# Token-selector image sums for images 4 to 15 moved from a GpSimd folding tree to ScalarE copies with an accumulator output

A Trainium2 kernel in raw Bass, reviewed for correctness before it was run.

## The reference

~~~python
import numpy as np
import jax
import jax.numpy as jnp
def _softmax(x, axis=-1):
    return jax.nn.softmax(x, axis=axis)
def _gelu(x):
    return jax.nn.gelu(x, approximate=True)
def _silu(x):
    return jax.nn.silu(x)
def _sigmoid(x):
    return jax.nn.sigmoid(x)
def _layernorm(x, axis=-1, eps=1e-05):
    m = jnp.mean(x, axis=axis, keepdims=True)
    v = jnp.var(x, axis=axis, keepdims=True)
    return (x - m) / jnp.sqrt(v + eps)
def _scatter_add(tgt, idx, src, axis=0):
    return tgt.at[idx].add(src)
def _segment_sum(src, seg, n):
    return jax.ops.segment_sum(src, seg, n)
kernel_name = 'mk_vit_tower_d1_tok_img1024_r4_126472'
def setup_inputs(seed: int=0):
    np.random.seed(seed)
    _w = jnp.asarray
    def _rec_inputs():
        import jax
        import jax.numpy as jnp
        _rk = jax.random.key(seed)
        x = -7.10856e-05 + 0.999911 * jax.random.normal(jax.random.fold_in(_rk, 1), (16, 4, 128, 256), jnp.float32)
        return x
    x = _rec_inputs()
    def _L0_tok_setup():
        import jax, jax.numpy as jnp
        import numpy as np
        NUM_GROUPS = 4
        IN_CHANNELS = 128
        HIDDEN = IN_CHANNELS // 4
        key = jax.random.key(seed)
        ks = jax.random.split(key, 5)
        B, G, C, D = (32, NUM_GROUPS, IN_CHANNELS, 256)
        x = jax.random.normal(ks[0], (B, G, C, D), dtype=jnp.float32)
        w1 = jax.random.normal(ks[1], (HIDDEN, C), dtype=jnp.float32) / np.sqrt(C)
        b1 = jnp.zeros((HIDDEN,), dtype=jnp.float32)
        w2 = jax.random.normal(ks[2], (C * G, HIDDEN), dtype=jnp.float32) / np.sqrt(HIDDEN)
        b2 = jnp.zeros((C * G,), dtype=jnp.float32)
        return {'x': x, 'w1': w1, 'b1': b1, 'w2': w2, 'b2': b2}
    _L0_tok_all = _L0_tok_setup()
    _L0_tok_in = {k: v for k, v in _L0_tok_all.items() if k in ('w1', 'b1', 'w2', 'b2')}
    del _L0_tok_all
    def _L0_attn_setup():
        import math
        import jax, jax.numpy as jnp
        import numpy as np
        B, S, D_MODEL, H = (2, 512, 256, 16)
        HEAD_DIM = D_MODEL // H
        NUM_BUCKETS = 32
        MAX_DISTANCE = 128
        SCALING = HEAD_DIM ** (-0.5)
        def _relative_position_bucket(relative_position, num_buckets=NUM_BUCKETS, max_distance=MAX_DISTANCE):
            num_buckets = num_buckets // 2
            relative_buckets = (relative_position > 0).astype(jnp.int32) * num_buckets
            relative_position = jnp.abs(relative_position)
            max_exact = num_buckets // 2
            is_small = relative_position < max_exact
            rp_f = jnp.maximum(relative_position, 1).astype(jnp.float32)
            rel_if_large = max_exact + (jnp.log(rp_f / max_exact) / math.log(max_distance / max_exact) * (num_buckets - max_exact)).astype(jnp.int32)
            rel_if_large = jnp.minimum(rel_if_large, num_buckets - 1)
            relative_buckets = relative_buckets + jnp.where(is_small, relative_position, rel_if_large)
            return relative_buckets
        def compute_bias(rel_emb, q_len, k_len):
            context_position = jnp.arange(q_len)[:, None]
            memory_position = jnp.arange(k_len)[None, :]
            relative_position = memory_position - context_position
            buckets = _relative_position_bucket(relative_position)
            values = rel_emb[buckets]
            return jnp.transpose(values, (2, 0, 1))[None]
        key = jax.random.key(seed)
        ks = jax.random.split(key, 6)
        inp = {'hidden_states': jax.random.normal(ks[0], (B, S, D_MODEL), jnp.float32), 'Wq': jax.random.normal(ks[1], (D_MODEL, D_MODEL), jnp.float32) * D_MODEL ** (-0.5), 'Wk': jax.random.normal(ks[2], (D_MODEL, D_MODEL), jnp.float32) * D_MODEL ** (-0.5), 'Wv': jax.random.normal(ks[3], (D_MODEL, D_MODEL), jnp.float32) * D_MODEL ** (-0.5), 'Wo': jax.random.normal(ks[4], (D_MODEL, D_MODEL), jnp.float32) * D_MODEL ** (-0.5), 'rel_emb': jax.random.normal(ks[5], (NUM_BUCKETS, H), jnp.float32)}
        return inp
    _L0_attn_all = _L0_attn_setup()
    _L0_attn_in = {k: v for k, v in _L0_attn_all.items() if k in ('Wq', 'Wk', 'Wv', 'Wo', 'rel_emb')}
    del _L0_attn_all
    def _L0_ffn_setup():
        import jax, jax.numpy as jnp
        import numpy as np
        B, T, D, H, E, K = (2, 512, 256, 1024, 8, 2)
        EPS = 1e-12
        def moe_forward(x, Wg, bg, W1, b1, W2, b2):
            gates = jax.nn.softmax(x @ Wg + bg, axis=-1)
            _, top_idx = jax.lax.top_k(gates, K)
            mask = jax.nn.one_hot(top_idx, E, dtype=gates.dtype).sum(axis=-2)
            g = gates * mask
            g = g / jnp.maximum(jnp.sum(jnp.abs(g), axis=-1, keepdims=True), EPS)
            h = jnp.einsum('btd,edh->bteh', x, W1) + b1[None, None]
            h = jax.nn.gelu(h, approximate=False)
            eo = jnp.einsum('bteh,ehd->bted', h, W2) + b2[None, None]
            return jnp.einsum('bte,bted->btd', g, eo)
        key = jax.random.key(seed)
        ks = jax.random.split(key, 8)
        s_d = 1.0 / np.sqrt(D)
        s_h = 1.0 / np.sqrt(H)
        return {'x': jax.random.normal(ks[0], (B, T, D), dtype=jnp.float32), 'Wg': jax.random.uniform(ks[1], (D, E), jnp.float32, -s_d, s_d), 'bg': jax.random.uniform(ks[2], (E,), jnp.float32, -s_d, s_d), 'W1': jax.random.uniform(ks[3], (E, D, H), jnp.float32, -s_d, s_d), 'b1': jax.random.uniform(ks[4], (E, H), jnp.float32, -s_d, s_d), 'W2': jax.random.uniform(ks[5], (E, H, D), jnp.float32, -s_h, s_h), 'b2': jax.random.uniform(ks[6], (E, D), jnp.float32, -s_h, s_h)}
    _L0_ffn_all = _L0_ffn_setup()
    _L0_ffn_in = {k: v for k, v in _L0_ffn_all.items() if k in ('Wg', 'bg', 'W1', 'b1', 'W2', 'b2')}
    del _L0_ffn_all
    return {'x': x, 'L0_tok_w1': _L0_tok_in['w1'], 'L0_tok_b1': _L0_tok_in['b1'], 'L0_tok_w2': _L0_tok_in['w2'], 'L0_tok_b2': _L0_tok_in['b2'], 'L0_attn_Wq': _L0_attn_in['Wq'], 'L0_attn_Wk': _L0_attn_in['Wk'], 'L0_attn_Wv': _L0_attn_in['Wv'], 'L0_attn_Wo': _L0_attn_in['Wo'], 'L0_attn_rel_emb': _L0_attn_in['rel_emb'], 'L0_ffn_Wg': _L0_ffn_in['Wg'], 'L0_ffn_bg': _L0_ffn_in['bg'], 'L0_ffn_W1': _L0_ffn_in['W1'], 'L0_ffn_b1': _L0_ffn_in['b1'], 'L0_ffn_W2': _L0_ffn_in['W2'], 'L0_ffn_b2': _L0_ffn_in['b2']}
def reference(x, L0_tok_w1, L0_tok_b1, L0_tok_w2, L0_tok_b2, L0_attn_Wq, L0_attn_Wk, L0_attn_Wv, L0_attn_Wo, L0_attn_rel_emb, L0_ffn_Wg, L0_ffn_bg, L0_ffn_W1, L0_ffn_b1, L0_ffn_W2, L0_ffn_b2):
    import jax
    import jax.numpy as jnp
    def _L0_tok_ref(x, w1, b1, w2, b2):
        import jax, jax.numpy as jnp
        import numpy as np
        NUM_GROUPS = 4
        IN_CHANNELS = 128
        HIDDEN = IN_CHANNELS // 4
        B, G, C, D = x.shape
        w = x.sum(axis=1).mean(axis=2)
        h = jax.nn.gelu(w @ w1.T + b1)
        w = h @ w2.T + b2
        w = w.reshape(B, C, G).transpose(2, 0, 1)
        w = jax.nn.softmax(w, axis=0)
        out = jnp.einsum('bgcd,gbc->bcd', x, w)
        return out
    def _L0_attn_ref(hidden_states, Wq, Wk, Wv, Wo, rel_emb):
        import math
        import jax, jax.numpy as jnp
        import numpy as np
        B, S, D_MODEL, H = (2, 512, 256, 16)
        HEAD_DIM = D_MODEL // H
        NUM_BUCKETS = 32
        MAX_DISTANCE = 128
        SCALING = HEAD_DIM ** (-0.5)
        def _relative_position_bucket(relative_position, num_buckets=NUM_BUCKETS, max_distance=MAX_DISTANCE):
            num_buckets = num_buckets // 2
            relative_buckets = (relative_position > 0).astype(jnp.int32) * num_buckets
            relative_position = jnp.abs(relative_position)
            max_exact = num_buckets // 2
            is_small = relative_position < max_exact
            rp_f = jnp.maximum(relative_position, 1).astype(jnp.float32)
            rel_if_large = max_exact + (jnp.log(rp_f / max_exact) / math.log(max_distance / max_exact) * (num_buckets - max_exact)).astype(jnp.int32)
            rel_if_large = jnp.minimum(rel_if_large, num_buckets - 1)
            relative_buckets = relative_buckets + jnp.where(is_small, relative_position, rel_if_large)
            return relative_buckets
        def compute_bias(rel_emb, q_len, k_len):
            context_position = jnp.arange(q_len)[:, None]
            memory_position = jnp.arange(k_len)[None, :]
            relative_position = memory_position - context_position
            buckets = _relative_position_bucket(relative_position)
            values = rel_emb[buckets]
            return jnp.transpose(values, (2, 0, 1))[None]
        b, s, _ = hidden_states.shape
        def shape(x):
            return x.reshape(b, s, H, HEAD_DIM).transpose(0, 2, 1, 3)
        q = shape(hidden_states @ Wq.T)
        k = shape(hidden_states @ Wk.T)
        v = shape(hidden_states @ Wv.T)
        position_bias = compute_bias(rel_emb, s, s)
        scores = jnp.einsum('bhqd,bhkd->bhqk', q, k) * SCALING + position_bias
        attn = jax.nn.softmax(scores, axis=-1)
        ctx = jnp.einsum('bhqk,bhkd->bhqd', attn, v)
        ctx = ctx.transpose(0, 2, 1, 3).reshape(b, s, D_MODEL)
        return ctx @ Wo.T
    def _L0_ffn_ref(x, Wg, bg, W1, b1, W2, b2):
        import jax, jax.numpy as jnp
        import numpy as np
        B, T, D, H, E, K = (2, 512, 256, 1024, 8, 2)
        EPS = 1e-12
        def moe_forward(x, Wg, bg, W1, b1, W2, b2):
            gates = jax.nn.softmax(x @ Wg + bg, axis=-1)
            _, top_idx = jax.lax.top_k(gates, K)
            mask = jax.nn.one_hot(top_idx, E, dtype=gates.dtype).sum(axis=-2)
            g = gates * mask
            g = g / jnp.maximum(jnp.sum(jnp.abs(g), axis=-1, keepdims=True), EPS)
            h = jnp.einsum('btd,edh->bteh', x, W1) + b1[None, None]
            h = jax.nn.gelu(h, approximate=False)
            eo = jnp.einsum('bteh,ehd->bted', h, W2) + b2[None, None]
            return jnp.einsum('bte,bted->btd', g, eo)
        return moe_forward(x, Wg, bg, W1, b1, W2, b2)
    h = _L0_tok_ref(x, L0_tok_w1, L0_tok_b1, L0_tok_w2, L0_tok_b2)
    h = h + _L0_attn_ref(_layernorm(h, axis=-1), L0_attn_Wq, L0_attn_Wk, L0_attn_Wv, L0_attn_Wo, L0_attn_rel_emb)
    h = h + _L0_ffn_ref(_layernorm(h, axis=-1), L0_ffn_Wg, L0_ffn_bg, L0_ffn_W1, L0_ffn_b1, L0_ffn_W2, L0_ffn_b2)
    return h
_drawn_inputs = setup_inputs
def setup_inputs(seed=0):
    import zlib
    import numpy as np
    out = dict(_drawn_inputs(seed))
    spreads = {'L0_tok_b1': (0.0, 0.1), 'L0_tok_b2': (0.0, 0.1)}
    factors = {'L0_ffn_b1': 3.409}
    for name, (base, spread) in spreads.items():
        noise = np.random.default_rng([zlib.crc32(name.encode()), seed]).standard_normal(out[name].shape)
        drawn = base * np.exp(spread * noise) if base else spread * noise
        out[name] = jnp.asarray(drawn.astype(out[name].dtype))
    for name, factor in factors.items():
        out[name] = (out[name] * factor).astype(out[name].dtype)
    return out
~~~

## The kernel before

This version passed the check below.

Parts that the change does not touch are left out, as marked.

~~~python
from contextlib import ExitStack
import numpy as np
import concourse.bass as bass
from concourse import mybir
F32 = mybir.dt.float32
I32 = mybir.dt.int32
ALU = mybir.AluOpType
ACT = mybir.ActivationFunctionType
AX = mybir.AxisListType
P = 128
B, G, S, D = 16, 4, 128, 256
DC = D // P
HEADS, HD = 16, 16
HPC = P // HD
CH = 4
NCH = HEADS // CH
TOKH = 32
E, H, TOPK = 8, 1024, 2
HC = H // P
BUCKETS, MAX_DIST = 32, 128
LN_EPS = 1e-5
GATE_EPS = 1e-12
NG = 4
N_TOK = B * S
SLOTS = N_TOK * TOPK
TILES = SLOTS // P + E - 1
REGION = N_TOK + P
LROWS = (E * REGION + P) // P
FOLD = 16
META = 4
HIGHEST = 3.0e38
def relative_buckets():
    r = np.arange(-(S - 1), S)
    half, exact = BUCKETS // 2, BUCKETS // 4
    far = np.maximum(np.abs(r), 1).astype(np.float32) / np.float32(exact)
    far = np.log(far) / np.float32(np.log(MAX_DIST / exact)) * np.float32(half - exact)
    far = np.minimum(exact + far.astype(np.int32), half - 1)
    bucket = np.where(r > 0, half, 0) + np.where(np.abs(r) < exact, np.abs(r), far)
    return (np.arange(BUCKETS)[:, None] == bucket[None, :]).astype(np.float32)
def vit_layer_kernel(nc, x, tok_w1, tok_b1, tok_w2, tok_b2, Wq, Wk, Wv, Wo, rel_emb,
                     Wg, bg, W1, b1, W2, b2, out):
    rel_hot = nc.inline_tensor(relative_buckets(), "rel_hot").ap()
    NREL = 2 * S - 1
    rel_dram = nc.dram_tensor("rel_dram", [HEADS, NREL + 1], F32)
    xn_dram = nc.dram_tensor("xn_dram", [N_TOK, D], F32)
    meta_dram = nc.dram_tensor("meta_dram", [E * REGION + P, META], F32)
    sum_dram = nc.dram_tensor("sum_dram", [N_TOK + P, D], F32)
    with ExitStack() as ctx:
        def sb(name, shape, dt=F32):
            return ctx.enter_context(nc.sbuf_tensor(name, shape, dt))
        def ps(name):
            return ctx.enter_context(nc.psum_tensor(name, [P, 512], F32))
        def sem(name):
            return ctx.enter_context(nc.semaphore(name))
        w1s = sb("w1s", [P, E * DC * H])
        xw2 = sb("xw2", [P, B * G * D])
        x_v = xw2[:, :].rearrange("p (b g d) -> p b g d", b=B, g=G)
        h_all = sb("h_all", [P, B * D])
        relb = sb("relb", [P, HEADS * S])
# ... lines 60 to 106 left out
        tok_now = sb("tok_now", [P, 1], I32)
        dst_now = sb("dst_now", [P, 1], I32)
        w_raw = [prob[i // 2][:, (i % 2) * DC * D:(i % 2 + 1) * DC * D] for i in range(4)]
        tok_w2_raw = prob[0][:, 2 * DC * D:2 * DC * D + G * TOKH]
        tok_w1_raw = prob[0][0:TOKH, 2 * DC * D + G * TOKH:2 * DC * D + G * TOKH + P]
        b1_raw = prob[1][0:E * HC, 2 * DC * D:2 * DC * D + P]
        rel_hot_s = prob[1][0:BUCKETS, 2 * DC * D + P:2 * DC * D + P + NREL]
        rel_emb_s = prob[1][0:BUCKETS, 3 * DC * D:3 * DC * D + HEADS]
        rel_rows = prob[1][0:HEADS, 3 * DC * D + HEADS:3 * DC * D + HEADS + NREL]
        rel_mirror = kbd
        mirror = xn1[:, 0:P]
        sel = w1s[:, (E - 1) * DC * H:E * DC * H]
        w2T_tok = sel[0:TOKH, 0:G * P]
        w1T_tok = sel[:, 512:512 + TOKH]
        tl, te = sel[:, 576:576 + G * B], sel[:, 640:640 + G * B]
        xsum, tmx, tsm, trc = (sel[:, 704 + i * B:704 + (i + 1) * B] for i in range(4))
        tokh = sel[0:TOKH, 768:768 + B]
        padrecs = sel[:, 800:800 + LROWS * META]
        fold = w1s[:, (E - 2) * DC * H:(E - 1) * DC * H]
        folded = sel[:, 1540:1540 + B * FOLD]
        pad_slot = sel[:, 1400:1400 + LROWS].bitcast(I32)
        hpre = prob[0][:, 0:H]
        hT = prob[0][:, H:2 * H]
        xs = prob[1][:, 0:D]
        xsT = prob[1][:, D:2 * D]
        ysum = prob[1][:, 2 * D:3 * D]
        yout = prob[1][:, 3 * D:4 * D]
        metas = kbd[:, 0:TILES * META]
        c_ge, c_gt, c_w = (kbd[0:1, 256 + i * TILES * E:][:, 0:n] for i, n in enumerate(
            (TILES * E, TILES * E, E * E)))
        c_e, c_pass, c_in, c_ok, c_row = (kbd[0:1, 1280 + i * TILES:1280 + (i + 1) * TILES] for i in range(5))
        tile_no = kbd[0:1, 1536:1536 + TILES]
        incl = kbd[0:1, 1600:1600 + E * E]
        psS = [ps("psS0"), ps("psS1")]
        psP = [ps("psP0"), ps("psP1")]
        psQK = ps("psQK")
        psVO = ps("psVO")
        psCX = ps("psCX")
        psG = ps("psG")
        LGC, RKC = DC * S, DC * S + E
        x_in = [sem(f"x_in{i}") for i in range(B // NG)]
        small_in, relemb_in = sem("small_in"), sem("relemb_in")
        relrow_out = sem("relrow_out")
        rel_in = sem("rel_in")
        w1_in = sem("w1_in")
        w2_in = sem("w2_in")
        b2_in = sem("b2_in")
        gp_const = sem("gp_const")
        gp_late = sem("gp_late")
        waited = {e: sem(f"waited_{n}") for e, n in ((nc.vector.engine, "dve"), (nc.gpsimd.engine, "pool"),
                                                    (nc.scalar.engine, "act"))}
        dv_const = sem("dv_const")
        setup_ps = sem("setup_ps")
        setup_sb = sem("setup_sb")
        rel_ps = sem("rel_ps")
        rel_sb = sem("rel_sb")
        xsum_ok, xpart, xpart_ok = sem("xsum_ok"), sem("xpart"), sem("xpart_ok")
        tokh_ps, tokh_sb = sem("tokh_ps"), sem("tokh_sb")
        tl_ps, tl_step, te_sb = sem("tl_ps"), sem("tl_step"), sem("te_sb")
        tok_first = sem("tok_first")
        tok_acc = sem("tok_acc")
        ln1, ln1_pow = sem("ln1"), sem("ln1_pow")
        cxT_ps, cxT_sb = sem("cxT_ps"), sem("cxT_sb")
        qk_ps, v_ps = sem("qk_ps"), sem("v_ps")
        qk_sb, v_sb = sem("qk_sb"), sem("v_sb")
        k_sb = [sem("k_sb0"), sem("k_sb1")]
        s_ps, s_min, s_exp, s_rcp = (sem(n) for n in ("s_ps", "s_min", "s_exp", "s_rcp"))
        pT_ps, pT_sb, pv_ps = sem("pT_ps"), sem("pT_sb"), sem("pv_ps")
        ctx_ok, o_ps, h2_sb = sem("ctx_ok"), sem("o_ps"), sem("h2_sb")
        ln2, ln2_pow, xn2_out, h_out = sem("ln2"), sem("ln2_pow"), sem("xn2_out"), sem("h_out")
        x2T_ps, x2T_sb, lg_ps, lg_sb = sem("x2T_ps"), sem("x2T_sb"), sem("lg_ps"), sem("lg_sb")
        gate_step, gate_exp, gate_exp_in = sem("gate_step"), sem("gate_exp"), sem("gate_exp_in")
        recs_out = sem("recs_out")
        rank_ps, pos_ok, scat = sem("rank_ps"), sem("pos_ok"), sem("scat")
        cnt_ps, cnt_step, tables_ok = sem("cnt_ps"), sem("cnt_step"), sem("tables_ok")
# ... lines 182 to 190 left out
        GATE_N = 28
        PICKS_AT = 22
        def hcol(b, n=1):
            return h_all[:, bass.ds(b * D, n * D)]
        def chunks(t, n, w):
            return t.rearrange("p (n w) -> p n w", n=n, w=w)
        def over(t, n):
# ... lines 198 to 202 left out
        def mask_keys(eng, b, c):
# ... lines 204 to 206 left out
            eng.tensor_tensor(
                chunks(kbd[:, c * HPC * S:(c + 1) * HPC * S], HPC, S),
                under(qkT[:, (DC + c) * S:(DC + c + 1) * S], HPC), over(hmask[:, :], S), ALU.mult) \
                .then_inc(k_sb[c], 1)
        def own_wait(eng):
            eng.sem_inc(waited[eng.engine], 1)
        def part(t, a, b):
            return t.rearrange("p (g b) -> p g b", g=G)[:, :, a:b]
        block = ctx.enter_context(nc.Block())
        @block.sync
        def _(sp):
            for t, w in enumerate((Wq, Wk, Wv, Wo)):
                sp.dma_start(chunks(w_raw[t], DC, D), w.rearrange("(c p) i -> p c i", p=P)) \
                    .then_inc(small_in, 16)
            for b in range(B):
                if b == NG:
                    sp.wait_ge(relrow_out, 16)
                sp.dma_start(x_v[:, b], x[b].rearrange("g c d -> c g d")).then_inc(x_in[b // NG], 16)
            w1_v = w1s[:, :].rearrange("p (e c h) -> p e c h", e=E, c=DC)
            for e in range(E):
                if e == E - 2:
                    sp.wait_ge(xpart_ok, B // NG - 1)
                if e == E - 1:
                    sp.wait_ge(tl_step, 12)
                    sp.wait_ge(pad_out, 16)
                sp.dma_start(w1_v[:, e], W1[e].rearrange("(c p) h -> p c h", p=P)).then_inc(w1_in, 16)
            w2_e = xw2[:, :].rearrange("p (e c d) -> p e c d", e=E, c=HC)
            def store_xn2(b):
                sp.wait_ge(ln2, LN2_N * (b + 1))
                sp.dma_start(xn_dram.ap()[bass.ds(b * S, S), :], xn2[:, :]).then_inc(xn2_out, 16)
                sp.dma_start(sum_dram.ap()[bass.ds(b * S, S), :], hcol(b)).then_inc(h_out, 16)
            with sp.Fori(0, E) as e:
                sp.wait_ge(tok_acc, (G - 1) * (2 * e + 2))
                sp.dma_start(w2_e[:, bass.ds(e, 1)], W2[bass.ds(e, 1)].rearrange(
                    "e (c p) d -> p e c d", p=P)).then_inc(w2_in, 16)
                for u in range(2):
                    store_xn2(2 * e + u)
            sp.dma_start(sum_dram.ap()[N_TOK:N_TOK + P, :], hcol(B - 1)).then_inc(h_out, 16)
            sp.wait_ge(s_min, NCH * B)
            sp.dma_start(relb[:, 0:E * D], b2.rearrange("e d -> (e d)").partition_broadcast(P)) \
                .then_inc(b2_in, 16)
            sp.wait_ge(tables_ok, 1)
            sp.wait_ge(scat, 16 * TOPK * B)
            def load_records(j):
                row = sp.value_load(tile_row[0:1, bass.ds(j, 1)], min_val=0, max_val=E * REGION)
                sp.dma_start(metas[:, bass.ds(j * META, META)],
                             meta_dram.ap()[bass.ds(row, P), :]).then_inc(metas_in, 16)
            load_records(0)
            with sp.Fori(1, TILES) as j:
                sp.wait_ge(metas_in, 16 * j)
                load_records(j)
            sp.wait_ge(y_scat, 16 * TILES)
            out_v = out.rearrange("b p d -> (b p) d")
            rows_ = N_TOK // 4
            for i in range(4):
                sp.dma_start(out_v[i * rows_:(i + 1) * rows_, :],
                             sum_dram.ap()[i * rows_:(i + 1) * rows_, :]).then_inc(fin_out, 16)
            sp.wait_ge(fin_out, 16 * 4)
        @block.gpsimd
        def _(pool):
# ... lines 267 to 311 left out
                pool.wait_ge(scat, 16 * NG * TOPK * (g + 1))
                pool.sem_inc(recs_out, 1)
            def step(i, front=True, late=True, nxt=True, batch=None, half=0):
                if nxt:
                    rstd_of(0, ln1, LN1_N * (i + 1) + 3, ln1_pow)
                if front and later(i, 2):
                    mask_keys(pool, i, 1)
                if late:
                    rstd_of(1, ln2, LN2_N * (i - 2) + 3, ln2_pow)
                if batch is not None:
                    scatter_records(batch, half * NG, (half + 1) * NG)
                    if half == TOPK - 1:
                        records_out(batch)
            def group(g, last=False):
                step(g * NG + 6)
                step(g * NG + 7, nxt=not last)
                step(g * NG + 8, front=not last, nxt=not last, batch=g, half=0)
                step(g * NG + 9, front=not last, nxt=not last, batch=g, half=1)
            fold_steps = [0]
            def fold_images(n):
                pool.wait_ge(x_in[n], 16 * NG)
                if n > 1:
                    pool.wait_ge(xpart_ok, n - 1)
                src, w = chunks(xw2[:, n * NG * G * D:(n + 1) * NG * G * D], NG, G * D), G * D // 2
                part_sums = chunks(fold, NG, w)
                while w >= FOLD:
                    dst = part_sums[:, :, 0:w] if w > FOLD else chunks(folded, B, FOLD)[:, n * NG:(n + 1) * NG]
                    i = pool.tensor_tensor(dst, src[:, :, 0:w], src[:, :, w:2 * w], ALU.add)
                    if w > FOLD:
                        i.then_inc(xpart, 1)
                        fold_steps[0] += 1
                        pool.wait_ge(xpart, fold_steps[0])
                        src = part_sums
                    w //= 2
                i.then_inc(xpart_ok, 1)
            fold_images(1)
            rstd_of(0, ln1, 3, ln1_pow)
            fold_images(2)
            step(0, late=False)
            fold_images(3)
            for i in range(1, NG + 2):
                step(i, late=i > 1)
            with pool.Fori(0, B // NG - 2) as g:
                group(g)
            group(B // NG - 2, last=True)
            pool.wait_ge(s_ps, NCH * B)
            pool.iota(tile_no, pattern=[[1, TILES]], base=0, channel_multiplier=0,
                      allow_small_or_imprecise_dtypes=True).then_inc(gp_late, 1)
            pool.memset(incl, 1.0).then_inc(gp_late, 1)
            pool.wait_ge(gp_late, 2)
            pool.affine_select(out=incl, in_=incl, compare_op=ALU.is_ge, fill=0.0, base=0,
                               pattern=[[1, E], [-1, E]], channel_multiplier=0).then_inc(gp_late, 1)
            scatter_records(B // NG - 1, 0, NG * TOPK)
            def gather(j):
                pool.wait_ge(tok_now_ok, j + 1)
                own_wait(pool)
                pool.indirect_dma_start(
                    out=xs, out_offset=None, in_=xn_dram.ap()[:, :],
                    in_offset=bass.IndirectOffsetOnAxis(ap=tok_now[:, 0:1], axis=0)) \
                    .then_inc(x_gath, 16)
            def scatter(j):
                pool.wait_ge(y_sb, j + 2)
                own_wait(pool)
                pool.indirect_dma_start(
                    out=sum_dram.ap()[:, :],
                    out_offset=bass.IndirectOffsetOnAxis(ap=dst_now[:, 0:1], axis=0),
                    in_=yout, in_offset=None, compute_op=ALU.add).then_inc(y_scat, 16)
            pool.wait_ge(h_out, 16 * (B + 1))
            pool.wait_ge(xn2_out, 16 * B)
# ... lines 381 to 393 left out
        def _(act):
            act.dma_start(rel_hot_s, rel_hot).then_inc(relemb_in, 16)
            act.dma_start(rel_emb_s, rel_emb).then_inc(relemb_in, 16)
            act.dma_start(tok_w1_raw, tok_w1).then_inc(small_in, 16)
            act.dma_start(chunks(tok_w2_raw, G, TOKH), tok_w2.rearrange("(c g) h -> c g h", g=G)) \
                .then_inc(small_in, 16)
            act.dma_start(tb1[:, :], tok_b1.unsqueeze(1)).then_inc(small_in, 16)
            act.dma_start(tb2[:, :], tok_b2.rearrange("(c g) -> c g", g=G)).then_inc(small_in, 16)
            act.dma_start(b1_raw, b1.rearrange("e (c p) -> (e c) p", p=P)).then_inc(small_in, 16)
            act.dma_start(chunks(wg_s[:, :], DC, E), Wg.rearrange("(c p) e -> p c e", p=P)) \
                .then_inc(small_in, 16)
            act.dma_start(bg_s[:, :], bg.partition_broadcast(P)).then_inc(small_in, 16)
# ... lines 406 to 409 left out
            act.wait_ge(relrow_out, 16)
            act.dma_start(chunks(rel_mirror[:, :], HEADS, S),
                          bass.AP(rel_dram, 0, [(1, P), (NREL + 1, HEADS), (1, S)])) \
                .then_inc(rel_in, 16)
# ... lines 414 to 420 left out
            def first_group(b):
                act.wait_ge(tl_step, 6 if isinstance(b, int) and b < NG else 12)
                act.activation(hcol(b), xw2[:, bass.ds(b * (G * D), D)], ACT.Copy,
                               scale=tsel[:, bass.ds(b, 1)]).then_inc(tok_first, 1)
            def cxT_evac(b):
                act.wait_ge(cxT_ps, b + 1)
                if later(b):
                    act.wait_ge(v_ps, min(b, B) if isinstance(b, int) else b)
                if isinstance(b, int) and b > B:
                    act.wait_ge(o_ps, b - 2)
                lo = 0 if later(b, 1) else DC * S
                hi = DC * S if isinstance(b, int) and b >= B else 2 * DC * S
                act.copy(cxT[:, lo:hi], psCX[:, lo:hi]).then_inc(cxT_sb, 1)
            def qk_evac(b):
# ... lines 435 to 438 left out
            def pT_evac(b, c):
                act.wait_ge(pT_ps, NCH * b + c + 1)
                if isinstance(b, int) and b == 0 and c < 2:
                    pass
                else:
                    act.wait_ge(pv_ps, NCH * b + c - 1)
                act.copy(pT[c % 2][:, :], psP[c % 2][:, :]).then_inc(pT_sb, 1)
# ... lines 446 to 480 left out
                if batch is not None:
                    gate_exps(batch)
                if back:
                    pT_evac(i - 1, 2)
                    pT_evac(i - 1, 3)
                if front:
                    exp(i, u, 0)
                if late:
                    x2T_evac(i - 2)
                if front:
                    exp(i, u, 1)
                if back or nxt:
                    cxT_evac(i + 1)
                if front:
                    v_evac(i)
            def gate_exps(g):
                act.wait_ge(gate_exp_in, g + 1)
                act.activation(gt["e"][:, :], gt["d"][:, :], ACT.Exp).then_inc(gate_exp, 1)
            select_hidden(0, 0, NG)
            select_exps(0, 0, NG)
            first_group(0)
            cxT_evac(0)
            step(0, 0, back=False, late=False)
            step(1, 1, late=False)
            select_hidden(1, NG, B)
            step(2, 0)
            select_exps(1, NG, B)
            for i in range(3, NG + 2):
                step(i, i % 2)
            def group(g, last=False):
                step(g * NG + 6, 0, batch=g)
                step(g * NG + 7, 1, nxt=not last)
                step(g * NG + 8, 0, front=not last, nxt=not last)
                step(g * NG + 9, 1, front=not last, back=not last, nxt=not last)
            with act.Fori(0, B // NG - 2) as g:
                group(g)
            group(B // NG - 2, last=True)
# ... lines 518 to 535 left out
        def _(pe):
# ... lines 537 to 543 left out
                bank = (psS + psP)[t]
                for ic in range(DC):
                    for oc in range(DC):
                        i = pe.transpose(bank[:, (ic * DC + oc) * P:(ic * DC + oc + 1) * P],
                                         w_raw[t][:, oc * D + ic * P:oc * D + ic * P + P], ident[:, :])
                i.then_inc(setup_ps, 1)
            pe.transpose(psQK[:, 0:TOKH], tok_w1_raw, ident[0:TOKH, 0:TOKH])
            pe.transpose(psQK[:, P:P + E * HC], b1_raw, ident[0:E * HC, 0:E * HC]).then_inc(setup_ps, 1)
            for g in range(G):
                i = pe.transpose(psVO[0:TOKH, g * P:(g + 1) * P], tok_w2_raw[:, g * TOKH:(g + 1) * TOKH],
                                 ident[:, :])
            i.then_inc(setup_ps, 1)
            pe.wait_ge(rel_in, 16)
            pe.wait_ge(setup_sb, 6)
            for c in range(NCH):
                pe.matmul((psS + psP)[c][:, :], mirror, rel_mirror[:, c * 512:(c + 1) * 512],
                          start=True, stop=True).then_inc(rel_ps, 1)
            def select_hiddens(n, a, b):
                pe.wait_ge(xsum_ok, n + 1)
                pe.wait_ge(rel_sb, 1)
                pe.matmul(psG[0:TOKH, 256 + a:256 + b], w1T_tok[:, :], xsum[:, a:b], start=True, stop=True) \
                    .then_inc(tokh_ps, 1)
            def select_logits(n, a, b):
                pe.wait_ge(tokh_sb, n + 1)
                for g in range(G):
                    i = pe.matmul(psG[:, 288 + g * B + a:288 + g * B + b], w2T_tok[:, g * P:(g + 1) * P],
                                  tokh[:, a:b], start=True, stop=True)
                i.then_inc(tl_ps, 1)
            def turn_both(b):
                if later(b, 1):
                    pe.wait_ge(ctx_ok, b - 1)
                    for c in range(DC):
                        i = pe.transpose(psCX[:, c * S:(c + 1) * S], ctx_n[:, c * P:(c + 1) * P], ident[:, :])
                if not (isinstance(b, int) and b >= B):
                    pe.wait_ge(ln1, LN1_N * (b + 1))
                    if later(b):
                        pe.wait_ge(cxT_sb, b)
# ... lines 581 to 604 left out
            def scores(b, c):
                if c % 2 == 0:
                    pe.wait_ge(k_sb[c // 2], b + 1)
                if isinstance(b, int) and b == 0 and c < 2:
                    pe.wait_ge(rel_sb, 5)
                else:
                    pe.wait_ge(s_min, NCH * b + c - 1)
                w = c // (NCH // DC)
# ... lines 613 to 623 left out
            def values(b, c):
                if c == 0:
                    pe.wait_ge(v_sb, b + 1)
                    pe.wait_ge(cxT_sb, min(b + 2, B + 1) if isinstance(b, int) else b + 2)
                pe.wait_ge(pT_sb, NCH * b + c + 1)
                for n in range(CH):
# ... lines 630 to 633 left out
            def out_project(b):
                pe.wait_ge(cxT_sb, b + 3)
                pe.wait_ge(v_sb, min(b + 2, B) if isinstance(b, int) else b + 2)
                if later(b):
                    pe.wait_ge(h2_sb, b)
# ... lines 639 to 642 left out
            def turn_xn2(b, batch):
                pe.wait_ge(ln2, LN2_N * (b + 1))
                if isinstance(b, int) and b == 0:
                    pe.wait_ge(tl_step, 1)
                else:
                    pe.wait_ge(lg_sb, b)
                if isinstance(b, int) and b == 1:
# ... lines 650 to 775 left out
        def _(dve):
# ... lines 777 to 784 left out
            dve.tensor_scalar(chunks(padrecs, LROWS, META)[:, :, 2:3], pad_slot.unsqueeze(2), float(N_TOK),
                              None, ALU.add).then_inc(pad_ok, 1)
            for t in range(4):
                dve.wait_ge(setup_ps, t + 1)
# ... lines 789 to 793 left out
            dve.tensor_copy(w2T_tok[:, :], psVO[0:TOKH, :]).then_inc(setup_sb, 1)
            dve.wait_ge(x_in[0], 16 * NG)
            dve.tensor_reduce(xsum[:, 0:NG], chunks(xw2[:, 0:NG * G * D], NG, G * D), AX.X, ALU.add) \
                .then_inc(xsum_ok, 1)
            for c in range(NCH):
                dve.wait_ge(rel_ps, c + 2)
                dve.tensor_scalar(relb[:, c * 512:(c + 1) * 512], (psS + psP)[c][:, :], -1.0, None,
                                  ALU.mult).then_inc(rel_sb, 1)
            def select_weights(n, a, b):
# ... lines 803 to 808 left out
                dve.wait_ge(tl_step, k + 1)
                dve.tensor_reduce(tmx[:, a:b], by_image(tl_v), AX.X, ALU.max).then_inc(tl_step, 1)
                dve.wait_ge(tl_step, k + 2)
                dve.tensor_tensor(tl_v, tl_v, under(tmx[:, a:b], G), ALU.subtract).then_inc(tl_step, 1)
                dve.wait_ge(te_sb, n + 1)
                dve.tensor_reduce(tsm[:, a:b], by_image(te_v), AX.X, ALU.add).then_inc(tl_step, 1)
                dve.wait_ge(tl_step, k + 4)
                dve.reciprocal(trc[:, a:b], tsm[:, a:b]).then_inc(tl_step, 1)
                dve.wait_ge(tl_step, k + 5)
                dve.tensor_tensor(ts_v, te_v, under(trc[:, a:b], G), ALU.mult).then_inc(tl_step, 1)
                dve.wait_ge(tl_step, k + 6)
            def norm_stats(i, src, sm, n):
                own_wait(dve)
                dve.bn_stats(st[i][:, :], src).then_inc(sm, 1)
                dve.wait_ge(sm, n + 1)
                own_wait(dve)
                dve.bn_aggr(mv[i][:, :], st[i][:, :]).then_inc(sm, 1)
                dve.wait_ge(sm, n + 2)
                dve.tensor_scalar(ve[i][:, :], mv[i][:, 1:2], LN_EPS, None, ALU.add).then_inc(sm, 1)
            def norm_out(i, src, sm, powd, b, dst):
                dve.wait_ge(powd, b + 1)
                dve.tensor_scalar(dst, src, mv[i][:, 0:1], rstd[i][:, 0:1], ALU.subtract, ALU.mult) \
                    .then_inc(sm, 1)
            def select_groups(b):
                dve.wait_ge(tok_first, b + 1)
                for g in range(1, G):
                    if g > 1:
                        dve.wait_ge(tok_acc, (G - 1) * b + g - 1)
                    dve.scalar_tensor_tensor(out=hcol(b), in0=xw2[:, bass.ds(b * (G * D) + g * D, D)],
                                             scalar=tsel[:, bass.ds(b + g * B, 1)], in1=hcol(b),
                                             op0=ALU.mult, op1=ALU.add).then_inc(tok_acc, 1)
                dve.wait_ge(tok_acc, (G - 1) * (b + 1))
                norm_stats(0, hcol(b), ln1, LN1_N * b)
# ... lines 842 to 866 left out
            def normalise(b):
                dve.wait_ge(s_rcp, b + 1)
                dve.wait_ge(pv_ps, NCH * (b + 1))
                if later(b):
                    dve.wait_ge(cxT_ps, b + 2)
                dve.tensor_tensor(chunks(ctx_n[:, :], HEADS, HD), chunks(psCX[:, 0:D], HEADS, HD),
                                  over(srcp[:, :], HD), ALU.mult).then_inc(ctx_ok, 1)
            def residual(b):
                dve.wait_ge(o_ps, b + 1)
                dve.wait_ge(v_ps, min(b + 3, B) if isinstance(b, int) else b + 3)
                dve.tensor_tensor(hcol(b), hcol(b), psVO[:, D:2 * D], ALU.add).then_inc(h2_sb, 1)
                dve.wait_ge(h2_sb, b + 1)
                norm_stats(1, hcol(b), ln2, LN2_N * b)
# ... lines 880 to 887 left out
            def gv(n):
                return chunks(gt[n][:, :], NG, E)
            def counted(g, k0):
                k = [k0]
# ... lines 892 to 896 left out
            def gate_inputs(g):
                then, k = counted(g, 0)
                dve.wait_ge(lg_sb, NG * (g + 1))
                then(dve.tensor_tensor(gv("lg"), chunks(lg_all[:, bass.ds(g * (NG * E), NG * E)], NG, E),
                                       under(bg_s[:, :], NG), ALU.add))
                then(dve.tensor_reduce(gs["mx"][:, :], gv("lg"), AX.X, ALU.max))
                dve.tensor_tensor(gv("d"), gv("lg"), over(gs["mx"][:, :], E), ALU.subtract) \
                    .then_inc(gate_exp_in, 1)
                assert k[0] == 2, k
            def gates(g):
                then, k = counted(g, 2)
                dve.wait_ge(gate_exp, g + 1)
                then(dve.tensor_reduce(gs["s"][:, :], gv("e"), AX.X, ALU.add))
                then(dve.reciprocal(gs["rc"][:, :], gs["s"][:, :]))
                then(dve.tensor_tensor(gv("g"), gv("e"), over(gs["rc"][:, :], E), ALU.mult))
                assert k[0] == 5, k
            def pick(then, src, top, index, hot):
                then(dve.tensor_reduce(gs[top][:, :], gv(src), AX.X, ALU.max))
                then(dve.tensor_tensor(gv("eq"), gv(src), over(gs[top][:, :], E), ALU.is_equal))
                then(dve.tensor_tensor(gv("c"), gv("eq"), under(e_minus[:, :], NG), ALU.mult))
                then(dve.tensor_reduce(gs[index][:, :], gv("c"), AX.X, ALU.min))
                then(dve.tensor_tensor(gv(hot), under(e_minus[:, :], NG), over(gs[index][:, :], E),
                                       ALU.is_equal))
# ... lines 920 to 923 left out
            def second_pick(g):
                then, k = counted(g, 10)
                then(dve.scalar_tensor_tensor(out=gt["g2"][:, :], in0=gt["h1"][:, :], scalar=-4.0,
                                              in1=gt["g"][:, :], op0=ALU.mult, op1=ALU.add))
                pick(then, "g2", "m2", "i2", "h2")
                assert k[0] == 16, k
            def records(g):
                then, k = counted(g, PICKS_AT)
                then(dve.tensor_tensor(gs["gs"][:, :], gs["m1"][:, :], gs["m2"][:, :], ALU.add))
                then(dve.tensor_scalar(gs["gm"][:, :], gs["gs"][:, :], GATE_EPS, None, ALU.max))
                then(dve.reciprocal(gs["gr"][:, :], gs["gm"][:, :]))
# ... lines 935 to 943 left out
            def picks(g):
                then, k = counted(g, 16)
                then(dve.tensor_tensor(gt["m"][:, :], gt["h1"][:, :], gt["h2"][:, :], ALU.add))
                then(dve.tensor_copy(gt["pre"][:, 0:E], seen[:, :]))
                for n in range(NG - 1):
                    then(dve.tensor_tensor(gt["pre"][:, (n + 1) * E:(n + 2) * E], gt["pre"][:, n * E:(n + 1) * E],
                                           gt["m"][:, n * E:(n + 1) * E], ALU.add))
                then(dve.tensor_tensor(seen[:, :], gt["pre"][:, (NG - 1) * E:NG * E],
                                       gt["m"][:, (NG - 1) * E:NG * E], ALU.add))
                assert k[0] == PICKS_AT, k
            def rows(g):
                then, k = counted(g, GATE_N - 3)
                dve.wait_ge(rank_ps, g + 1)
                then(dve.tensor_tensor(gv("d"), chunks(psG[:, RKC:RKC + NG * E], NG, E),
                                       under(e_base[:, :], NG), ALU.add))
                dve.tensor_tensor(gt["eq"][:, :], gt["d"][:, :], gt["h1"][:, :], ALU.mult)
                then(dve.tensor_tensor(gt["c"][:, :], gt["d"][:, :], gt["h2"][:, :], ALU.mult))
                dve.tensor_reduce(gs["mx"][:, :], gv("eq"), AX.X, ALU.add)
                then(dve.tensor_reduce(gs["s"][:, :], gv("c"), AX.X, ALU.add))
                pos_v = pos[:, :].rearrange("p (n k) -> p n k", k=TOPK)
                dve.tensor_copy(pos_v[:, :, 0], gs["mx"][:, :])
# ... lines 965 to 993 left out
                if gate is not None:
                    first_pick(gate)
                if pick_ is not None:
                    records(pick_)
                if front:
                    biased(i, u, 1)
                if back:
                    normalise(i - 1)
                if front:
                    biased(i, u, 2)
                    biased(i, u, 3)
                if late:
                    keep_logits(i - 2)
            select_weights(0, 0, NG)
            select_groups(0)
            first_norm(0)
            step(0, 0, back=False, late=False)
            step(1, 1, late=False)
            dve.wait_ge(xpart_ok, B // NG - 1)
            dve.tensor_reduce(xsum[:, NG:B], chunks(folded, B, FOLD)[:, NG:B], AX.X, ALU.add) \
                .then_inc(xsum_ok, 1)
            step(2, 0)
            select_weights(1, NG, B)
            for i in range(3, NG + 2):
                step(i, i % 2)
            def group(g, last=False):
                step(g * NG + 6, 0, gate=g)
                step(g * NG + 7, 1, nxt=not last, pick_=g)
                step(g * NG + 8, 0, front=not last, nxt=not last, place=g)
                step(g * NG + 9, 1, front=not last, back=not last, nxt=not last)
            with dve.Fori(0, B // NG - 2) as g:
                group(g)
            group(B // NG - 2, last=True)
            g = B // NG - 1
            gate_inputs(g)
            gates(g)
            first_pick(g)
            second_pick(g)
            picks(g)
# ... lines 1033 to 1042 left out
            then(dve.tensor_copy(c_n[:, :], psG[0:1, 0:E]))
            then(dve.tensor_scalar(c_i[:, :], c_n[:, :], float(P - 1), None, ALU.add))
            then(dve.tensor_scalar(c_i[:, :], c_i[:, :], 7, None, ALU.arith_shift_right))
            then(dve.tensor_copy(c_t[:, :], c_i[:, :]))
            then(dve.tensor_tensor(te_(c_w, E, E), te_(incl, E, E), under(c_t[:, :], E), ALU.mult))
            then(dve.tensor_reduce(c_end[:, :], te_(c_w, E, E), AX.X, ALU.add))
            then(dve.tensor_tensor(te_(c_ge, TILES, E), over(tile_no[:, :], E), under(c_end[:, :], TILES),
                                   ALU.is_ge))
            then(dve.tensor_tensor(te_(c_gt, TILES, E), te_(c_ge, TILES, E), under(c_t[:, :], TILES), ALU.mult))
            dve.tensor_reduce(c_e[:, :], te_(c_ge, TILES, E), AX.X, ALU.add)
            then(dve.tensor_reduce(c_pass[:, :], te_(c_gt, TILES, E), AX.X, ALU.add))
            dve.tensor_scalar(tile_e[:, :], c_e[:, :], float(E - 1), None, ALU.min)
            dve.tensor_scalar(c_ok[:, :], c_e[:, :], float(E), float(P), ALU.is_lt, ALU.mult)
            then(dve.tensor_tensor(c_in[:, :], tile_no[:, :], c_pass[:, :], ALU.subtract))
            then(dve.tensor_tensor(c_in[:, :], c_in[:, :], c_ok[:, :], ALU.mult))
            then(dve.scalar_tensor_tensor(out=c_row[:, :], in0=c_e[:, :], scalar=float(REGION), in1=c_in[:, :],
                                          op0=ALU.mult, op1=ALU.add))
            dve.tensor_copy(tile_row[:, :], c_row[:, :]).then_inc(tables_ok, 1)
            def token_numbers(j):
# ... lines 1062 to 1073 left out
            def result(j, e):
                dve.wait_ge(y_ps, j + 2)
                dve.wait_ge(y_sb, j + 1)
                dve.tensor_tensor(ysum, psVO[:, 0:D], relb[:, bass.ds(e * D, D)], ALU.add).then_inc(y_step, 1)
                dve.wait_ge(y_step, j + 2)
                if not (isinstance(j, int) and j == 0):
# ... lines 1080 to 1111 left out
_INS = ['x', 'L0_tok_w1', 'L0_tok_b1', 'L0_tok_w2', 'L0_tok_b2', 'L0_attn_Wq', 'L0_attn_Wk', 'L0_attn_Wv',
        'L0_attn_Wo', 'L0_attn_rel_emb', 'L0_ffn_Wg', 'L0_ffn_bg', 'L0_ffn_W1', 'L0_ffn_b1', 'L0_ffn_W2',
        'L0_ffn_b2']
def kernel(**inputs):
# ... lines 1116 to 1119 left out
    for name in _INS:
        a = np.ascontiguousarray(inputs[name])
        arrays[f"in_{name}"] = a
        args.append(nc.dram_tensor(f"in_{name}", a.shape, mybir.dt.from_np(a.dtype), kind="ExternalInput").ap())
    args.append(nc.dram_tensor("out_0", (B, S, D), F32, kind="ExternalOutput").ap())
# ... lines 1125 to 1128 left out
~~~

## The change

The per-channel sums of the last twelve images feed the token-selector MLP, and a halving tree of adds on GpSimd plus a final VectorE reduction used to produce them. The new version gives each of these images one ScalarE `Copy` activation over its 1024 elements, whose accumulator output goes straight into that image's column of `xsum`. The elementwise result goes to a scratch area `summed`, which lies in the not yet loaded expert-6 part of `w1s`. One semaphore, `xrest_ok`, counts the twelve sums and releases both the selector matmul and the load of that W1 slice.

~~~diff
--- before.py
+++ after.py
@@ -25,9 +25,8 @@
 SLOTS = N_TOK * TOPK
 TILES = SLOTS // P + E - 1
 REGION = N_TOK + P
 LROWS = (E * REGION + P) // P
-FOLD = 16
 META = 4
 HIGHEST = 3.0e38
 def relative_buckets():
     r = np.arange(-(S - 1), S)
@@ -121,10 +120,9 @@
         tl, te = sel[:, 576:576 + G * B], sel[:, 640:640 + G * B]
         xsum, tmx, tsm, trc = (sel[:, 704 + i * B:704 + (i + 1) * B] for i in range(4))
         tokh = sel[0:TOKH, 768:768 + B]
         padrecs = sel[:, 800:800 + LROWS * META]
-        fold = w1s[:, (E - 2) * DC * H:(E - 1) * DC * H]
-        folded = sel[:, 1540:1540 + B * FOLD]
+        summed = w1s[:, (E - 2) * DC * H:(E - 2) * DC * H + G * D]
         pad_slot = sel[:, 1400:1400 + LROWS].bitcast(I32)
         hpre = prob[0][:, 0:H]
         hT = prob[0][:, H:2 * H]
         xs = prob[1][:, 0:D]
@@ -159,9 +157,9 @@
         setup_ps = sem("setup_ps")
         setup_sb = sem("setup_sb")
         rel_ps = sem("rel_ps")
         rel_sb = sem("rel_sb")
-        xsum_ok, xpart, xpart_ok = sem("xsum_ok"), sem("xpart"), sem("xpart_ok")
+        xsum_ok, xrest_ok = sem("xsum_ok"), sem("xrest_ok")
         tokh_ps, tokh_sb = sem("tokh_ps"), sem("tokh_sb")
         tl_ps, tl_step, te_sb = sem("tl_ps"), sem("tl_step"), sem("te_sb")
         tok_first = sem("tok_first")
         tok_acc = sem("tok_acc")
@@ -224,9 +222,9 @@
                 sp.dma_start(x_v[:, b], x[b].rearrange("g c d -> c g d")).then_inc(x_in[b // NG], 16)
             w1_v = w1s[:, :].rearrange("p (e c h) -> p e c h", e=E, c=DC)
             for e in range(E):
                 if e == E - 2:
-                    sp.wait_ge(xpart_ok, B // NG - 1)
+                    sp.wait_ge(xrest_ok, B - NG)
                 if e == E - 1:
                     sp.wait_ge(tl_step, 12)
                     sp.wait_ge(pad_out, 16)
                 sp.dma_start(w1_v[:, e], W1[e].rearrange("(c p) h -> p c h", p=P)).then_inc(w1_in, 16)
@@ -326,30 +324,10 @@
                 step(g * NG + 6)
                 step(g * NG + 7, nxt=not last)
                 step(g * NG + 8, front=not last, nxt=not last, batch=g, half=0)
                 step(g * NG + 9, front=not last, nxt=not last, batch=g, half=1)
-            fold_steps = [0]
-            def fold_images(n):
-                pool.wait_ge(x_in[n], 16 * NG)
-                if n > 1:
-                    pool.wait_ge(xpart_ok, n - 1)
-                src, w = chunks(xw2[:, n * NG * G * D:(n + 1) * NG * G * D], NG, G * D), G * D // 2
-                part_sums = chunks(fold, NG, w)
-                while w >= FOLD:
-                    dst = part_sums[:, :, 0:w] if w > FOLD else chunks(folded, B, FOLD)[:, n * NG:(n + 1) * NG]
-                    i = pool.tensor_tensor(dst, src[:, :, 0:w], src[:, :, w:2 * w], ALU.add)
-                    if w > FOLD:
-                        i.then_inc(xpart, 1)
-                        fold_steps[0] += 1
-                        pool.wait_ge(xpart, fold_steps[0])
-                        src = part_sums
-                    w //= 2
-                i.then_inc(xpart_ok, 1)
-            fold_images(1)
             rstd_of(0, ln1, 3, ln1_pow)
-            fold_images(2)
             step(0, late=False)
-            fold_images(3)
             for i in range(1, NG + 2):
                 step(i, late=i > 1)
             with pool.Fori(0, B // NG - 2) as g:
                 group(g)
@@ -495,8 +473,15 @@
                     v_evac(i)
             def gate_exps(g):
                 act.wait_ge(gate_exp_in, g + 1)
                 act.activation(gt["e"][:, :], gt["d"][:, :], ACT.Exp).then_inc(gate_exp, 1)
+            def sum_image(b):
+                if b % NG == 0:
+                    act.wait_ge(x_in[b // NG], 16 * NG)
+                act.activation(summed, xw2[:, b * G * D:(b + 1) * G * D], ACT.Copy,
+                               accum_out=xsum[:, b:b + 1]).then_inc(xrest_ok, 1)
+            for b in range(NG, B):
+                sum_image(b)
             select_hidden(0, 0, NG)
             select_exps(0, 0, NG)
             first_group(0)
             cxT_evac(0)
@@ -558,9 +543,12 @@
             for c in range(NCH):
                 pe.matmul((psS + psP)[c][:, :], mirror, rel_mirror[:, c * 512:(c + 1) * 512],
                           start=True, stop=True).then_inc(rel_ps, 1)
             def select_hiddens(n, a, b):
-                pe.wait_ge(xsum_ok, n + 1)
+                if n == 0:
+                    pe.wait_ge(xsum_ok, 1)
+                else:
+                    pe.wait_ge(xrest_ok, B - NG)
                 pe.wait_ge(rel_sb, 1)
                 pe.matmul(psG[0:TOKH, 256 + a:256 + b], w1T_tok[:, :], xsum[:, a:b], start=True, stop=True) \
                     .then_inc(tokh_ps, 1)
             def select_logits(n, a, b):
@@ -1008,11 +996,8 @@
             select_groups(0)
             first_norm(0)
             step(0, 0, back=False, late=False)
             step(1, 1, late=False)
-            dve.wait_ge(xpart_ok, B // NG - 1)
-            dve.tensor_reduce(xsum[:, NG:B], chunks(folded, B, FOLD)[:, NG:B], AX.X, ALU.add) \
-                .then_inc(xsum_ok, 1)
             step(2, 0)
             select_weights(1, NG, B)
             for i in range(3, NG + 2):
                 step(i, i % 2)
~~~

## The check

The check is the build for the chip, then a run in the instruction-level simulator with its race detector on. The run must end, and the outputs must be finite and agree with the reference within bounds. The ways it can end:

A. it passes
B. a data race: two accesses to the same memory (SBUF, PSUM or DRAM) that nothing orders, a PSUM bank conflict among them
C. a semaphore race: a wait that different increments can meet, or an increment or clear that is not ordered with a wait and can change what the wait sees
D. deadlock or hang: instructions wait on each other for ever, whether the build finds the cycle, the simulator stops, or the run times out
E. NaN or inf turns up in an output or on the way
F. wrong values: finite, but they differ from the reference by more than the check allows
G. a read of memory that was never written or still holds another tile's data, or an access out of bounds
H. the build refuses the kernel: no space, an operand or instruction that the hardware rules do not allow, or a check of the builder such as low-precision accumulation
I. the chip stops the program with an error

## The review, before the run

**The scratch `summed` (least trusted).** It is one slice, `w1s[:, (E - 2) * DC * H:(E - 2) * DC * H + G * D]`, columns 12288 to 13311. `for b in range(NG, B): sum_image(b)` writes all of it twelve times. The only waits are `act.wait_ge(x_in[b // NG], 16 * NG)` at b = 4, 8 and 12. Those wait for input DMAs and say nothing about the previous activation.

Images 4 and 5 therefore write the same 1024 columns with no semaphore between them, and so does every later pair. Each activation increments `xrest_ok`, but ScalarE never waits on it.

The kernel elsewhere does not rely on one engine's program order for reused bytes:
- The removed tree had `if n > 1: pool.wait_ge(xpart_ok, n - 1)` before it rewrote `fold`, which GpSimd alone touched.
- `result` has `dve.wait_ge(y_sb, j + 1)` before it rewrites `ysum`, apparently only against its own earlier read.
- `bn_stats` and `bn_aggr` rewrites fall behind counts that include their earlier readers.

No passing code shown has an unguarded rewrite on one engine outside PE. In-order writes of a value nobody reads would do no harm to the numbers. If the detector wants a completion before the next overlapping write, this is a write-after-write race. The shown code does not settle that rule.

**`xsum`.** VectorE writes columns 0 to 3 and ScalarE writes 4 to 15, so the bytes are disjoint. PE reads 0 to 3 after `pe.wait_ge(xsum_ok, 1)` and 4 to 15 after `pe.wait_ge(xrest_ok, B - NG)`. Twelve increments meet a wait of 12. The accumulator output should replace the column, so no earlier memset is needed.

**`xw2`.** Each of `x_in[1..3]` receives 4 × 16 = 64, and ScalarE waits for 64. Later readers of images 4 to 15 wait on `tl_step` 12, which follows from the second selector pass and so from `xrest_ok` 12. W2 overwrites come after `tok_acc`, which needs `first_group`, later in ScalarE order. Safe.

**W1 slices.** Expert 6 loads after `sp.wait_ge(xrest_ok, B - NG)`, so the DMA cannot meet a scratch write. Expert 7, where `xsum` lives, still waits for `tl_step` 12 and `pad_out`. Safe.

**Deadlock.** ScalarE now blocks until all x loads have landed. SP issues these before any W1 load. Its only wait among them is `relrow_out`, which ScalarE itself waits for earlier, before its `rel_mirror` load. No x load needs anything that ScalarE does after the sums. GpSimd and VectorE only lose waits.

**PSUM `psG`.** The second `select_hiddens` no longer waits for VectorE to finish step 1. VectorE's earlier reads of this bank are in `select_weights(0)`. `turn_both(0)` waits on `ln1`, which VectorE raises after that read, provided PE runs it first, as the step order of the other engines suggests. ScalarE's first hidden read is ordered by `tokh_sb`. Probably safe, though PE's call order is not shown.

**Lost side orders.** The removed `xpart_ok` wait on VectorE and the folds on GpSimd likely ordered nothing that the steady loop needs. The key-mask handover to GpSimd has its own counters.

**Semaphore races.** Only ScalarE raises `xrest_ok`, and both waits use its final value. `xsum_ok` now ends at 1.

**Build and numerics.** `Copy` through `activation` is already used in `first_group`. The slice shapes match: 1024 in, 1024 out, one accumulator column. An fp32 sum of 1024 values in another order changes only rounding.

The decisive question is whether the repeated writes to `summed` count as ordered.

A 0.41, B 0.50, C 0.01, D 0.02, E 0.01, F 0.02, G 0.01, H 0.02, I 0.00

Forecast: B

## The result

The version failed with a data race.

~~~text
RaceCondition: Single-core race (core 0)
WRITE(w1s) without proper synchronization with prior op WRITE(w1s) which is Activation instruction #13, but this WRITE is only synchronized with Activation instructions through #10.
Prior Instruction I-555 : ACT Activation wait:S[x_in1]>=64 out=[dt.float32@w1s_set+12288:[[16384, 128], [1, 1024]], dt.float32@w1s_set+15044:[[16384, 128], [1, 1]]] in=[dt.float32@xw2_set+4096:[[16384, 128], [1, 1024]], 0, 1, 0] func=ActivationFunctionType.Copy  update:S[xrest_ok]++1
Current Instruction I-556 : ACT Activation out=[dt.float32@w1s_set+12288:[[16384, 128], [1, 1024]], dt.float32@w1s_set+15045:[[16384, 128], [1, 1]]] in=[dt.float32@xw2_set+5120:[[16384, 128], [1, 1024]], 0, 1, 0] func=ActivationFunctionType.Copy  update:S[xrest_ok]++1
~~~

## The repair

A later version passed the same check. Against the failing version:

~~~diff
--- before.py
+++ after.py
@@ -115,19 +115,19 @@
         rel_mirror = kbd
         mirror = xn1[:, 0:P]
         sel = w1s[:, (E - 1) * DC * H:E * DC * H]
         w2T_tok = sel[0:TOKH, 0:G * P]
         w1T_tok = sel[:, 512:512 + TOKH]
         tl, te = sel[:, 576:576 + G * B], sel[:, 640:640 + G * B]
         xsum, tmx, tsm, trc = (sel[:, 704 + i * B:704 + (i + 1) * B] for i in range(4))
         tokh = sel[0:TOKH, 768:768 + B]
         padrecs = sel[:, 800:800 + LROWS * META]
-        summed = w1s[:, (E - 2) * DC * H:(E - 2) * DC * H + G * D]
+        summed = w1s[:, (E - 2) * DC * H:(E - 2) * DC * H + 2 * G * D]
         pad_slot = sel[:, 1400:1400 + LROWS].bitcast(I32)
         hpre = prob[0][:, 0:H]
         hT = prob[0][:, H:2 * H]
         xs = prob[1][:, 0:D]
         xsT = prob[1][:, D:2 * D]
         ysum = prob[1][:, 2 * D:3 * D]
         yout = prob[1][:, 3 * D:4 * D]
         metas = kbd[:, 0:TILES * META]
         c_ge, c_gt, c_w = (kbd[0:1, 256 + i * TILES * E:][:, 0:n] for i, n in enumerate(
@@ -471,19 +471,21 @@
                     cxT_evac(i + 1)
                 if front:
                     v_evac(i)
             def gate_exps(g):
                 act.wait_ge(gate_exp_in, g + 1)
                 act.activation(gt["e"][:, :], gt["d"][:, :], ACT.Exp).then_inc(gate_exp, 1)
             def sum_image(b):
                 if b % NG == 0:
                     act.wait_ge(x_in[b // NG], 16 * NG)
-                act.activation(summed, xw2[:, b * G * D:(b + 1) * G * D], ACT.Copy,
+                if b >= NG + 2:
+                    act.wait_ge(xrest_ok, b - NG - 1)
+                act.activation(summed[:, b % 2 * G * D:(b % 2 + 1) * G * D], xw2[:, b * G * D:(b + 1) * G * D], ACT.Copy,
                                accum_out=xsum[:, b:b + 1]).then_inc(xrest_ok, 1)
             for b in range(NG, B):
                 sum_image(b)
             select_hidden(0, 0, NG)
             select_exps(0, 0, NG)
             first_group(0)
             cxT_evac(0)
             step(0, 0, back=False, late=False)
             step(1, 1, late=False)
~~~

## Which parts matter

Each of these was run through the same check:

- only the part of the repair at lines 124 to 124 (from `summed = w1s[:, (E - 2) * DC * H:(E - 2) * DC * H + G * D]`) of the failing version: was refused by the build ("AssertionError: activation free size mismatch: AP[0] has 2048 elements per partition, AP[1] has 1024 elements per partition /   line 1110, in kernel: vit_layer_kernel(nc, *args) /   line 371, in vit_layer_kernel: @block.scalar")
- only the part of the repair at lines 480 to 480 (from `act.activation(summed, xw2[:, b * G * D:(b + 1) * G * D], ACT.Copy,`) of the failing version: was refused by the build ("IndexError: slice (Some(1024), Some(2048), None) for dimension 1 is out of range [0, 1024] for [128, 1024] /   line 1112, in kernel: vit_layer_kernel(nc, *args) /   line 371, in vit_layer_kernel: @block.scalar")

## Why

**The fault.** `summed` is one fixed slice, `w1s[:, (E - 2) * DC * H:(E - 2) * DC * H + G * D]`. With E = 8, DC = 2 and H = 1024 it starts at column 12288 and is 1024 columns wide. `for b in range(NG, B): sum_image(b)` issues twelve ScalarE activations, and each writes all of it. The only wait in `sum_image` is `act.wait_ge(x_in[b // NG], 16 * NG)`, taken when `b % NG == 0`. It concerns input DMAs. Every activation raises `xrest_ok`, but ScalarE never waits on that semaphore.

**How the message arises.** I-555 reads `xw2` at +4096, which is 4 × 1024, so it is image 4. Its accumulator column is +15044. `sel` starts at 7 × 2048 = 14336 and `xsum` at 704 within it, so column 4 of `xsum` is 14336 + 704 + 4 = 15044.

I-556 reads +5120 and accumulates into +15045, so it is image 5. It carries no wait. Both write `w1s` from +12288, count 1024.

The checker numbers I-555 as Activation instruction #13 and finds I-556 ordered only behind Activation instructions through #10. It does not take issue order on ScalarE as ordering these two writes. This is a write-after-write race at the first repeated use of the scratch. The `xsum` columns differ and are not the conflict.

**The repair.** Three edits act together:
- The slice becomes `2 * G * D` wide, columns 12288 to 14335, which ends exactly where `sel` begins.
- The output becomes `summed[:, b % 2 * G * D:(b % 2 + 1) * G * D]`, so images 4 and 5 use different halves. This removes the reported pair.
- `if b >= NG + 2: act.wait_ge(xrest_ok, b - NG - 1)` orders each later write behind the previous writer of its half. That writer is image b − 2, and its increment is number (b − 2) − NG + 1 = b − NG − 1. For b = 6 the wait is 1, for b = 15 it is 10.

The existing `sp.wait_ge(xrest_ok, B - NG)` still holds back the expert-6 load until all twelve writes are counted, and the wider scratch stays inside that expert's slice.

The repair separates the two accesses the tool named and orders each later reuse of a half. What it protects is data that no printed line reads, because only the accumulator outputs are used.

**What the part runs show.** The wider slice alone fails to build, with 2048 elements against 1024. The halved output index, with the wait but without the wider slice, fails to build, with a slice out of range. These two edits are therefore one change.

No run isolates the wait. By the code, two halves without it would leave images 4 and 6 unordered on half 0 (not run). The wait alone, with one scratch, would leave images 4 and 5 as they are (not run). A smaller repair would keep one scratch and use `act.wait_ge(xrest_ok, b - NG)` for `b > NG`, which serialises the sums (not run). The second half lets each sum wait two back instead of one.

**Not settled.** Which wait accounts for "through #10" cannot be told, since part of the ScalarE code is left out.

## On a chip

Probably only the checker objects: the two unordered writes hit scratch that no printed line reads, and the load that replaces it waits for all twelve `xrest_ok` increments, so the order of the copies would not reach the output. This rests on the printed code and on the Trainium skill's "PSUM — Partial Sum Buffer", which states that the ScalarE queue is strict FIFO and that an increment attached to an engine instruction fires on its completion. No run on a chip is shown.

## The review in hindsight

The review forecast B and was right, with the exact pair. The deciding step was "Images 4 and 5 therefore write the same 1024 columns with no semaphore between them", together with the observation that ScalarE never waits on `xrest_ok`.

It left 0.41 on A because it could not settle whether in-order writes of unread data count as ordered. Its supporting evidence was slightly off target. The removed `if n > 1: pool.wait_ge(xpart_ok, n - 1)` and apparently the `y_sb` wait before `ysum`, whose increment is not printed, order a rewrite behind an earlier read. They are not clean examples of one write waiting for another write by the same engine. They showed the kernel's general habit of not relying on an engine's program order, which pointed the right way without proving the rule for two writes.

## What to carry to other kernels

When an instruction is used only for its accumulator output, its elementwise output is still a write and still needs ordering. Look for a scratch that a loop writes again with no wait on the previous trip's own increment, even on one engine and even if nothing reads it. If n halves alternate, the wait must cover the write of the trip n back, and any reader of it, and the first waiting trip must come no later than the first reuse of a half.
